# A change to a kernel

A Trainium2 kernel in Tile. Each change is traced through the code before it is run; then its result is given, and at the end why.

## The inputs

The reference program's inputs, by name, type and shape:

~~~text
L0_attn_x: float32 [8, 512, 256]
L0_attn_qkv_w: float32 [768, 256]
L0_attn_qkv_b: float32 [768]
L0_attn_w1w: float32 [64, 256]
L0_attn_w2w: float32 [64, 256]
L0_attn_r1w: float32 [64, 256]
L0_attn_r2w: float32 [64, 256]
L0_attn_memv_w: float32 [256, 256]
L0_attn_memv_b: float32 [256]
L0_attn_memg_w: float32 [16, 256]
L0_attn_memg_b: float32 [16]
L0_attn_mem_scale: float32 [16]
L0_attn_iter_mix: float32 []
L0_attn_out_w: float32 [256, 256]
L0_attn_out_b: float32 [256]
L0_attn_decay_logits: float32 [16]
L0_ffn_w1: float32 [4, 256, 1024]
L0_ffn_b1: float32 [4, 1024]
L0_ffn_w2: float32 [4, 1024, 256]
L0_ffn_b2: float32 [4, 256]
L0_ffn_wr: float32 [256, 4]
L0_ffn_br: float32 [4]
~~~

## The kernel

This version passes the check below. Parts that the changes do not touch are left out, as marked.

~~~python
from contextlib import ExitStack
import concourse.bass as bass
import concourse.tile as tile
from concourse import mybir
from concourse._compat import with_exitstack
from concourse.bass_types import dram_disjoint_views
from concourse.masks import make_identity
F32 = mybir.dt.float32
F32R = mybir.dt.float32r
BF16 = mybir.dt.bfloat16
I32 = mybir.dt.int32
AF = mybir.ActivationFunctionType
ALU = mybir.AluOpType
AX = mybir.AxisListType
PSUM = bass.MemoryType.PSUM
DRAM = bass.MemoryType.DRAM
P = 128
B, T, D, H, DH = 8, 512, 256, 16, 16
NC = T // P
KD = D // P
E, HID = 4, 1024
KH = HID // P
NL = 6
LN_EPS = 1e-5
BIG = 1e30
HUGE = 3e38
LEAST = -87.0
SCALE = DH**-0.5
NST = 4
ROW = 3 * DH
MAXROW = P - 2
VW = 32
GT = 256
ZONE = B * T + GT
G = 2 * B * T // GT + E - 1
IDLE = E * ZONE
RW = 264
R_GATE, R_ID = D, D + E
R_G, R_S, R_R, R_A, R_N = 0, 16, 32, 36, 37
L_W1, L_R1, L_W2, L_R2, L_G, L_U, L_N = 0, 96, 192, 288, 384, 400, 496
def f32(ap):
    return ap.bitcast(F32)
@with_exitstack
def tile_plucker_attention_moe(
# ... lines 45 to 64 left out
    dbg=None,
):
    nc = tc.nc
    ET = mybir.EngineType
    keep = ctx.enter_context(tc.tile_pool(name="keep", bufs=1))
    ident = keep.tile([P, P], F32, name="ident")
    make_identity(nc, ident)
    neghalf = keep.tile([P, NC], F32, name="neghalf")
# ... lines 73 to 81 left out
    with ExitStack() as sa:
        cons = sa.enter_context(tc.tile_pool(name="cons", bufs=1))
        sp_ = ExitStack()
        early = sp_.enter_context(tc.tile_pool(name="early", bufs=1, side="right"))
        px = sa.enter_context(tc.tile_pool(name="px", bufs=4))
        dr = sa.enter_context(tc.tile_pool(name="dr", bufs=2, space=DRAM))
        ps_mm = sa.enter_context(tc.tile_pool(name="ps_mm", bufs=3, space=PSUM))
        ps_s = sa.enter_context(tc.tile_pool(name="ps_s", bufs=2, space=PSUM))
        ps_t = sa.enter_context(tc.tile_pool(name="ps_t", bufs=2, space=PSUM))
# ... lines 91 to 93 left out
        xs = {}
        su = ExitStack()
        p1 = p2 = su.enter_context(tc.tile_pool(name="su", bufs=2, side="right"))
        def load_x(b):
            xs[b] = px.tile([P, NC, RW], F32, tag="x", name=f"x{b}")
# ... lines 99 to 103 left out
        def split_weight(src, n, name, eng, st=None, pool=early):
            if st is None:
                st = p2.tile([P, KD, 512], F32, tag="wst", name=f"{name}_st")
# ... lines 107 to 114 left out
        qkb_sb = early.tile([P, 4], F32, name="qkb_sb")
# ... lines 116 to 118 left out
        rowb = cons.tile([P, R_N], F32, name="rowb")
# ... lines 120 to 124 left out
        st = p2.tile([P, KD, 512], F32, tag="wst", name="wvm_st")
# ... lines 126 to 147 left out
        causal = cons.tile([P, T], BF16, name="causal")
# ... lines 149 to 160 left out
        before = cons.tile([P, P], F32, name="before")
# ... lines 162 to 172 left out
        ones_b = cons.tile([P, P], BF16, name="ones_b")
        nc.gpsimd.memset(ones_b, 1.0)
        lower = cons.tile([P, E, E], F32, name="lower")
# ... lines 176 to 178 left out
        qst = [cons.tile([P, 2, 2, T], F32R, name=f"qst{i}") for i in range(NST)]
        kst = [cons.tile([P, 2, T], F32R, name=f"kst{i}") for i in range(NST)]
# ... lines 181 to 205 left out
        cvec = cons.tile([P, D], F32, name="cvec")
# ... lines 207 to 215 left out
        al = cons.tile([P, 2], F32, name="al")
# ... lines 217 to 230 left out
        for i in range(2):
# ... lines 232 to 245 left out
            for c in range(NC):
                at = (i * NC + c) * H
# ... lines 248 to 251 left out
        def three(ps, lhs, rhs, more=False):
            n = 3 * KD
            i = 0
            for k in range(KD):
                for a, w in ((0, 0), (0, 1), (1, 0)):
                    nc.tensor.matmul(
                        ps, lhsT=lhs(a, k), rhs=rhs(w, k),
                        start=(i == 0), stop=(i == n - 1 and not more),
# ... lines 260 to 263 left out
        p2 = sa.enter_context(tc.tile_pool(name="p2", bufs=2))
        e1 = sp_.enter_context(tc.tile_pool(name="e1", bufs=1, side="right"))
        e2 = sp_.enter_context(tc.tile_pool(name="e2", bufs=2, side="right"))
        pm = sp_.enter_context(tc.tile_pool(name="pm", bufs=4, side="right"))
        po = sa.enter_context(tc.tile_pool(name="po", bufs=5))
        mems, scrs, xsps, vals = {}, {}, {}, {}
        def stack(b, g):
            at = (4 * b + g) % NST
            for r in range(2):
                rows_ = slice(64 * r, 64 * r + ROW)
                heads = slice(g % 2 * 4 + r, g % 2 * 4 + r + 3, 2)
                for dst, m in ((qst[at][rows_, :, r, :], g // 2), (kst[at][rows_], 2 + g // 2)):
# ... lines 276 to 281 stand in the diff
            for cc in range(NC // 2):
                tp = mm(f"xtp{b}_{cc}")
                for i in range(2):
                    for k in range(KD):
                        nc.tensor.transpose(
                            tp[:, k * 2 * P + i * P : k * 2 * P + (i + 1) * P],
                            xb[:, 2 * cc + i, k * P : (k + 1) * P], ident,
                        )
                def post(cc=cc, tp=tp):
# ... lines 291 to 299 stand in the diff
                    ps = mm(f"qk{b}_{m}")
                    three(
                        ps,
                        lambda a, k: wqk_s[a][:, k, m * P : (m + 1) * P],
                        lambda w, k: xsp[:, w, k, :],
# ... lines 305 to 325 stand in the diff
            pl = e1.tile([P, NC, L_N], F32, tag="pl", name=f"pl{b}")
            for c in range(NC):
                ps = mm(f"pl{b}_{c}")
                three(
                    ps[:, : L_N - L_R1],
                    lambda a, k: xsp[:, a, k, c * P : (c + 1) * P],
                    lambda w, k: wl_s[w][:, k, :],
                )
                def post(c=c, ps=ps):
                    nc.scalar.copy(pl[:, c, L_R1:], ps[:, : L_N - L_R1])
                    if c < NC - 1:
                        return
                    nc.gpsimd.memset(pl[0:1, 0, L_W1:L_R1], 0.0)
                    nc.sync.dma_start(
                        out=pl[1:P, :, L_W1:L_R1], in_=pl[0 : P - 1, :, L_U:]
                    )
                    nc.sync.dma_start(
# ... lines 343 to 351 stand in the diff
        def remember(b):
            pl = vals.pop((b, "pl"))
            a1 = pl[:, :, L_W1:L_W2].rearrange("p c (g n) -> p c g n", n=6)
            a2 = pl[:, :, L_W2:L_G].rearrange("p c (g n) -> p c g n", n=6)
            G = 2 * H
            t1 = e1.tile([P, NC, G, NL], F32, tag="t1", name=f"t1_{b}")
            t2 = e1.tile([P, NC, G, NL], F32, tag="t2", name=f"t2_{b}")
            wide = [P, NC, G, 3]
            pool = nc.gpsimd
# ... lines 361 to 366 stand in the diff
            yield
# ... lines 368 to 373 stand in the diff
            yield
# ... lines 375 to 380 stand in the diff
                    t1[:, :, H:, hi : hi + 3],
                    t2[:, :, H:, hi : hi + 3],
                    ALU.subtract,
                )
# ... lines 385 to 400 stand in the diff
            pool.tensor_tensor(
                sw, rn[:, 0, :].rearrange("p (c h) -> p c h", h=H), dec[:, 1], ALU.mult
            )
            both = [P, 2, NC, H, NL]
            lws_lrd = e1.tile(both, F32, tag="t1", name=f"lws_lrd{b}")
            lws, lrd = lws_lrd[:, 0], lws_lrd[:, 1]
            rdm_mix = e1.tile(both, F32, tag="t2", name=f"rdm_mix{b}")
            rdm, mix = rdm_mix[:, 0], rdm_mix[:, 1]
            pool.tensor_tensor(lws, lw, sw.unsqueeze(3).to_broadcast(full), ALU.mult)
            ous = {}
            def outer(c):
                ous[c] = ou = e2.tile([P, NO], F32, tag="ou", name=f"ou{b}_{c}")
                mat = [P, H, NL, NL]
                pool.tensor_tensor(
                    ou.rearrange("p (h i j) -> p h i j", h=H, i=NL),
                    lws[:, c].unsqueeze(3).to_broadcast(mat),
# ... lines 417 to 424 stand in the diff
            for c in range(NC):
                ou = ous.pop(c)
                for hf in range(2):
                    cols = slice(hf * (NO // 2), (hf + 1) * (NO // 2))
                    ps = mm(f"cum{b}_{c}_{hf}")
                    nc.tensor.matmul(
                        ps[:, : NO // 2], lhsT=before, rhs=ou[:, cols],
                        start=True, stop=(run is None),
                    )
                    if run is not None:
                        nc.tensor.matmul(
                            ps[:, : NO // 2], lhsT=ones, rhs=run[:, cols], start=False, stop=True
# ... lines 437 to 439 left out
                    if (c, hf) == (0, 1):
                        run = ou
                    if (c, hf) == (1, 0):
                        new = e1.tile([P, NO], F32, tag="run", name=f"run{b}")
                        pool.tensor_tensor(new, run, ou, ALU.add)
                    if (c, hf) == (1, 1):
                        run = new
                    if (c, hf) == (2, 1):
                        pool.tensor_tensor(run, run, ou, ALU.add)
                    def post(c=c, hf=hf, ps=ps):
                        pv = ps[:, : NO // 2].rearrange("p (h i j) -> p h i j", h=H // 2, i=NL)
                        hs = slice(hf * (H // 2), (hf + 1) * (H // 2))
                        nc.vector.tensor_tensor(
                            pv, pv,
                            lrd[:, c, hs, :].unsqueeze(2).to_broadcast([P, H // 2, NL, NL]),
                            ALU.mult,
                        )
# ... lines 457 to 488 stand in the diff
                nc.vector.scalar_tensor_tensor(
                    y, mems.pop((b, c)), gated[:, c : c + 1], y, ALU.mult, ALU.add
                )
                if c == 1:
                    yield
            yield
        def values(b):
            xsp = xsps.pop(b)
            vp = vps[b % 2]
            for c in range(NC):
                ps = mm(f"vm{b}_{c}")
                three(
                    ps,
                    lambda a, k: xsp[:, a, k, c * P : (c + 1) * P],
                    lambda w, k: wvm_s[w][:, k, :],
                    more=True,
                )
                nc.tensor.matmul(ps[:, D:], lhsT=one2, rhs=mbr, start=False, stop=True)
                def post(c=c, ps=ps):
                    nc.scalar.copy(
                        vp[:, c, :, 0:DH], ps[:, :D].rearrange("p (h d) -> p h d", d=DH)
# ... lines 510 to 515 stand in the diff
            at, p, r = (4 * b + h // 4) % NST, h % 4 // 2, h % 2
# ... lines 517 to 536 stand in the diff
                yield
# ... lines 538 to 562 stand in the diff
            at = (4 * b + g) % NST
            pts = {}
            def bank(i, heads):
                w = T if i < 2 else 2 * P
                if heads[0] == 0:
                    pts[i] = p2.tile([P, 4, w], F32, tag=f"pt{w}", name=f"pt{b}_{g}_{i}")
                st = ps_t.tile([P, T], F32, tag="t", name=f"st{b}_{g}_{i}_{heads[0]}")
# ... lines 570 to 581 stand in the diff
                    pts[i][:, heads[0] :: 2, :w][:, : len(heads)],
                    st.rearrange("p (j q) -> p j q", q=w),
                    AF.Exp, scale=SCALE,
                )
                if (i, heads) in ((0, (3,)), (1, (3,)), (2, (1, 3))):
                    for _, at0 in SHARE[i]:
                        diag = pts[i][:, :, at0 : at0 + P]
# ... lines 589 to 592 left out
            def sums(i):
                if i == 0:
                    outs[b, g, "ps"] = ps_o.tile([P, T], F32, tag="o", name=f"o{b}_{g}")
                o = outs[b, g, "ps"]
                for kc, at0 in SHARE[i]:
                    for j in range(4):
                        nc.tensor.matmul(
                            o[32 * j : 32 * j + VW, kc * P :],
                            lhsT=vps[b % 2][:, kc, 4 * g + j, :],
                            rhs=pts[i][:, j, at0 : at0 + T - kc * P],
                            start=(i == 0), stop=(i == 2),
                            tile_position=(0, 32 * j),
                        )
                if i == 2:
                    outs[b, g] = po.tile([P, T], F32, tag="oT", name=f"oT{b}_{g}")
                    nc.scalar.copy(outs[b, g], outs.pop((b, g, "ps")))
            return bank, sums
# ... lines 610 to 617 stand in the diff
                for g in range(4):
                    nc.tensor.transpose(
                        tp[:, g * P : (g + 1) * P], outs[b, g][:, c * P : (c + 1) * P], ident
                    )
                def after():
                    tv = tp.rearrange("p (h w) -> p h w", w=VW)
                    rr = p2.tile([P, H, 1], F32, tag="rr", name=f"rr{b}_{c}")
                    nc.vector.reciprocal(rr, tv[:, :, DH : DH + 1])
                    so[c] = p2.tile([P, D], F32, tag="so", name=f"so{b}_{c}")
                    nc.vector.tensor_tensor(
                        so[c].rearrange("p (h d) -> p h d", h=H), tv[:, :, :DH],
                        rr.to_broadcast([P, H, DH]), ALU.mult,
                    )
                return after
            def back(c):
                tp = mm(f"sotp{b}_{c}")
                for k in range(KD):
                    nc.tensor.transpose(
                        tp[:, k * P : (k + 1) * P], so[c][:, k * P : (k + 1) * P], ident
                    )
# ... lines 638 to 646 stand in the diff
                three(
                    ps[:, :D],
# ... lines 649 to 673 stand in the diff
            for c in range(NC):
                yield back(c)
                if c + 2 < NC:
                    yield turn(c + 2)
                if c > 0:
                    yield out_(c - 1)
            yield out_(NC - 1)
        def route(b):
            row = xs[b]
            y = row[:, :, :D]
# ... lines 684 to 694 left out
            for cc in range(NC // 2):
                if cc == 1:
                    lps = mm(f"lg{b}")
                    logits(0)
                tp = mm(f"x1tp{b}_{cc}")
                for i in range(2):
                    for k in range(KD):
                        nc.tensor.transpose(
                            tp[:, k * 2 * P + i * P : k * 2 * P + (i + 1) * P],
                            y[:, 2 * cc + i, k * P : (k + 1) * P], ident,
                        )
                def after(cc=cc, tp=tp):
                    x1T[cc] = p1.tile([P, KD, 2 * P], F32, tag="x1T", name=f"x1T{b}_{cc}")
                    nc.scalar.copy(x1T[cc], tp.rearrange("p (k t) -> p k t", k=KD))
                yield after
            nc.sync.dma_start(
                out=acc[b * T : (b + 1) * T, :].rearrange("(c p) d -> p c d", p=P), in_=y
            )
            logits(1)
# ... lines 714 to 760 stand in the diff
            nc.tensor.matmul(
# ... lines 762 to 771 stand in the diff
                nc.vector.tensor_tensor(
                    place, pps[:, : NC * E].rearrange("p (c e) -> p c e", e=E),
                    ends.unsqueeze(1).to_broadcast(few), ALU.add,
                )
                nc.vector.tensor_tensor(ends, pps[:, NC * E : n], ends, ALU.add)
                atf = p2.tile([P, 2, NC], F32, tag="atf", name=f"atf{b}")
                for k in range(2):
                    mine = p2.tile(few, F32, tag="mine", name=f"mine{b}_{k}")
                    nc.vector.scalar_tensor_tensor(
                        mine, rank, float(k), place, ALU.is_equal, ALU.mult
                    )
                    nc.vector.tensor_reduce(atf[:, k, :], mine, AX.X, ALU.add)
                nc.vector.tensor_copy(at, atf)
            yield places
            for c in range(NC):
                for k in range(2):
                    nc.gpsimd.indirect_dma_start(
                        out=ways[(b * NC + c) * 2 + k],
                        out_offset=bass.IndirectOffsetOnAxis(ap=at[:, k, c : c + 1], axis=0),
# ... lines 791 to 795 left out
        def expert_weights(pool, raws):
            w2r.append(pool.tile([P, E, 2, KH, D], F32R, name="w2r"))
            csum.append(pool.tile([P, D], F32, name="csum"))
# ... lines 799 to 803 left out
            got = {}
            def load(i):
                e, q = pieces[i]
                got[i] = raws.tile([P, n, D], F32, tag="raw", name=f"w2raw{e}_{q}")
# ... lines 808 to 815 left out
            for i, (e, q) in enumerate(pieces):
# ... lines 817 to 819 left out
                for k in range(n):
# ... lines 821 to 823 left out
                    else:
                        nc.vector.scalar_tensor_tensor(
                            part, raw[:, k, :], by, part, ALU.mult, ALU.add
                        )
                nc.vector.tensor_tensor(
                    w[:, e, 1, ms, :], raw, f32(w[:, e, 0, ms, :]), ALU.subtract
# ... lines 830 to 832 left out
                if i % 2:
                    yield
# ... lines 835 to 837 left out
                    ps[:, :D], lhsT=ones, rhs=parts[:, i, :], start=(i == 0), stop=False
                )
            nc.tensor.matmul(ps[:, :D], lhsT=ones[:E, :], rhs=bb, start=False, stop=True)
            def post():
                nc.vector.tensor_copy(cs, ps[:, :D])
            yield post
# ... lines 844 to 878 stand in the diff
        }
        def step(kind, b):
            if not 0 <= b < B:
                return
            if (kind, b) not in work:
# ... lines 884 to 890 stand in the diff
                if k in "XLVM":
                    step(k, b + 1)
# ... lines 893 to 906 stand in the diff
                        if k == "g":
# ... lines 908 to 921 stand in the diff
                q = s + LAG
                if h == 0 and b + 1 < B:
                    load_x(b + 1)
                if q % 4 == 0 and 8 <= q < 16 * B:
                    stack(q // 16, q % 16 // 4)
                if s == 16 * (B - 1) + 7:
                    sp_.close()
                    last = ctx.enter_context(
                        tc.tile_pool(name="last", bufs=1, side="right", reuse_waits="tile")
                    )
                    raws = sa.enter_context(
                        tc.tile_pool(name="raws", bufs=2, side="right", reuse_waits="tile")
                    )
                    work["W"] = expert_weights(last, raws)
                banks, sums = [], []
                w, i = divmod(s - LAG, 4)
                if 0 <= w < 4 * B:
                    if i == 0:
# ... lines 940 to 965 stand in the diff
        f1 = sb.enter_context(tc.tile_pool(name="f1", bufs=1, reuse_waits="tile"))
        f2 = sb.enter_context(tc.tile_pool(name="f2", bufs=2, reuse_waits="tile"))
        f3 = sb.enter_context(tc.tile_pool(name="f3", bufs=3, reuse_waits="tile"))
        f6 = sb.enter_context(tc.tile_pool(name="f6", bufs=6, reuse_waits="tile"))
        f8 = sb.enter_context(tc.tile_pool(name="f8", bufs=8, reuse_waits="tile"))
        ps_x = sb.enter_context(tc.tile_pool(name="ps_x", bufs=1, space=PSUM, reuse_waits="tile"))
# ... lines 972 to 976 left out
        steps = small([P, B * T // GT], "steps")
        stepi = small([P, B * T // GT], "stepi", I32)
        nc.gpsimd.iota(stepi, pattern=[[GT, B * T // GT]], base=0, channel_multiplier=0)
        nc.vector.tensor_copy(steps, stepi)
        gi = small([P, G], "gi", I32)
        nc.gpsimd.iota(gi, pattern=[[1, G]], base=0, channel_multiplier=0)
        gf = small([P, G], "gf")
# ... lines 984 to 986 left out
        TG = GT // P
# ... lines 988 to 998 left out
        for e in range(E):
            end = nc.values_load(
# ... lines 1001 to 1041 left out
        def fetch_rows(g):
# ... lines 1043 to 1045 left out
            at = nc.values_load(reg[0:1, 0, g : g + 1], engines=[ET.SP], min_val=0, max_val=IDLE)
# ... lines 1047 to 1063 left out
        def split(g, k):
            w1g, raw = group[g]["w1g"], group[g]["raw"][:, k, :]
            nc.scalar.copy(w1g[:, 0, k, :], raw)
            nc.vector.tensor_tensor(w1g[:, 1, k, :], raw, f32(w1g[:, 0, k, :]), ALU.subtract)
        def gather(g):
# ... lines 1069 to 1074 left out
            mine = f2.tile([P, TG, E], F32, tag="mine", name=f"mine{g}")
# ... lines 1076 to 1082 left out
        def turn(g):
            xg = group[g]["xg"]
            tp = ps_x.tile([P, KD, GT], F32, tag="x", name=f"xt{g}")
# ... lines 1086 to 1090 left out
            xsp = f2.tile([P, 2, KD, GT], F32R, tag="xsp", name=f"xgs{g}")
# ... lines 1092 to 1128 left out
            gr["ps", c] = ps = ps_y.tile([P, D], F32, tag="y", name=f"y{g}_{c}")
# ... lines 1130 to 1147 left out
        def finish(g):
# ... lines 1149 to 1154 left out
            st = f2.tile([P, TG, 6], F32, tag="st", name=f"st{g}")
            mv = f2.tile([P, TG, 2], F32, tag="mv", name=f"mv{g}")
# ... lines 1157 to 1160 left out
            ve = f2.tile([P, TG], F32, tag="ve", name=f"ve{g}")
            nc.vector.tensor_scalar(ve, mv[:, :, 1], LN_EPS, None, ALU.add)
            rstd = f2.tile([P, TG], F32, tag="rstd", name=f"rstd{g}")
# ... lines 1164 to 1170 left out
            first = list(ended)
# ... lines 1172 to 1274 left out
def kernel(**inputs):
# ... lines 1276 to 1279 left out
    for name, v in arrays_of(inputs).items():
        feeds[f"in_{name}"] = v
        dt = mybir.dt.from_np(v.dtype)
        args.append(nc.dram_tensor(f"in_{name}", v.shape, dt, kind="ExternalInput").ap())
    args.append(nc.dram_tensor("out_y", (B * T + GT, D), F32, kind="ExternalOutput").ap())
# ... lines 1285 to 1288 left out
~~~

## The check

Each version is built for the chip and then run in the instruction-level simulator with its race detector on. The run must end, and the outputs must be finite and agree with the reference within bounds. A version can fail by a data race, a semaphore race, a deadlock, NaN or inf, wrong values, a read of memory that it has not written, or a refusal by the build. The simulator fills memory that was never written with NaN and refuses most reads of bytes that still belong to an earlier tile. Tile gives a tile its slot at its first write; tiles of one tag take their slots in the order in which the code first writes them, while other ready work may be reordered; a deadlock over slots is found when the kernel is built.

## Change 1, to the kernel above

~~~diff
--- before.py
+++ after.py
@@ -276,6 +276,22 @@
                     nc.sync.dma_start(
                         out=f32(dst), in_=scrs[b, m][heads].rearrange("p k t -> k p t")
                     )
+        pending = []
+        def later(f, n=1):
+            pending.append([n, f])
+        def settle():
+            now = [p for p in pending if p[0] <= 1]
+            pending[:] = [[p[0] - 1, p[1]] for p in pending if p[0] > 1]
+            for _, f in now:
+                more = f()
+                if callable(more):
+                    later(more)
+        def chain(fs, n=1):
+            def one(i):
+                fs[i]()
+                if i + 1 < len(fs):
+                    later(lambda: one(i + 1), n)
+            later(lambda: one(0), n)
         def project(b):
             xb = xs[b][:, :, :D]
             xsp = xsps[b] = e1.tile([P, 2, KD, T], F32R, tag="xsp", name=f"xsp{b}")
@@ -291,9 +307,11 @@
                     cols = slice(cc * 2 * P, (cc + 1) * 2 * P)
                     tpv = tp.rearrange("p (k t) -> p k t", k=KD)
                     nc.scalar.copy(xsp[:, 0, :, cols], tpv)
-                    nc.vector.tensor_tensor(
-                        xsp[:, 1, :, cols], tpv, f32(xsp[:, 0, :, cols]), ALU.subtract
-                    )
+                    def rest():
+                        nc.vector.tensor_tensor(
+                            xsp[:, 1, :, cols], tpv, f32(xsp[:, 0, :, cols]), ALU.subtract
+                        )
+                    return rest
                 yield post
             for half in range(2):
                 for m in (half, 2 + half):
@@ -305,21 +323,21 @@
                     )
                     def post(m=m, ps=ps):
                         sp = e2.tile([P, 2, T], F32R, tag="qksp", name=f"qksp{b}_{m}")
-                        nc.scalar.activation(
-                            sp[:, 0, :], ps, AF.Identity, bias=qkb_sb[:, m : m + 1]
+                        bias = qkb_sb[:, m : m + 1]
+                        nc.scalar.activation(sp[:, 0, :], ps, AF.Identity, bias=bias)
+                        nc.scalar.activation(f32(sp[:, 1, :]), ps, AF.Identity, bias=bias)
+                        scr = scrs[b, m] = dr.tile(
+                            [8, ROW, T], F32, tag=f"scr{m}", name=f"scr{b}_{m}"
                         )
-                        nc.vector.scalar_tensor_tensor(
-                            sp[:, 1, :], ps, qkb_sb[:, m : m + 1], f32(sp[:, 0, :]),
-                            ALU.add, ALU.subtract,
-                        )
-                        scr = dr.tile([8, ROW, T], F32, tag=f"scr{m}", name=f"scr{b}_{m}")
-                        for i, a in enumerate((0, 0, 1) if m < 2 else (0, 1, 0)):
-                            nc.sync.dma_start(
-                                out=scr[:, i * DH : (i + 1) * DH, :], in_=f32(sp[:, a, :])
+                        def rest():
+                            nc.gpsimd.tensor_tensor(
+                                sp[:, 1, :], f32(sp[:, 1, :]), f32(sp[:, 0, :]), ALU.subtract
                             )
-                        scrs[b, m] = scr
-                        c = (m % 2) * 2 + m // 2
-                        nc.gpsimd.tensor_tensor(xb[:, c, :], xb[:, c, :], cvec, ALU.add)
+                            for i, a in enumerate((0, 0, 1) if m < 2 else (0, 1, 0)):
+                                nc.sync.dma_start(
+                                    out=scr[:, i * DH : (i + 1) * DH, :], in_=f32(sp[:, a, :])
+                                )
+                        return rest
                     yield post
         def lines(b):
             xsp = xsps[b]
@@ -343,9 +361,12 @@
                         out=pl[0:1, 1:NC, L_W1:L_R1], in_=pl[P - 1 : P, 0 : NC - 1, L_U:]
                     )
                     arg = vals[b, "arg"] = e2.tile([P, 2, NC, H], F32, tag="arg", name=f"arg{b}")
-                    nc.vector.tensor_tensor(
-                        arg[:, 1], pl[:, :, L_G:L_U],
-                        rowb[:, R_G : R_G + H].unsqueeze(1).to_broadcast([P, NC, H]), ALU.add,
+                    later(
+                        lambda: nc.vector.tensor_tensor(
+                            arg[:, 1], pl[:, :, L_G:L_U],
+                            rowb[:, R_G : R_G + H].unsqueeze(1).to_broadcast([P, NC, H]), ALU.add,
+                        ),
+                        2,
                     )
                 vals[b, "pl"] = pl
                 yield post
@@ -361,6 +382,7 @@
             pool.tensor_tensor(
                 t1[:, :, :, 0:3], a1[:, :, :, 0:1].to_broadcast(wide), a2[:, :, :, 1:4], ALU.mult
             )
+            yield
             pool.tensor_tensor(
                 t1[:, :, :, 3:6], a1[:, :, :, 2:5], a2[:, :, :, 3:6], ALU.mult
             )
@@ -368,6 +390,7 @@
             pool.tensor_tensor(
                 t2[:, :, :, 0:3], a1[:, :, :, 1:4], a2[:, :, :, 0:1].to_broadcast(wide), ALU.mult
             )
+            yield
             pool.tensor_tensor(
                 t2[:, :, :, 3:6], a1[:, :, :, 3:6], a2[:, :, :, 2:5], ALU.mult
             )
@@ -375,6 +398,7 @@
             lw = e1.tile([P, NC, H, NL], F32, tag="lw", name=f"lw{b}")
             lr = e1.tile([P, NC, H, NL], F32, tag="lr", name=f"lr{b}")
             pool.tensor_tensor(lw, t1[:, :, :H, :], t2[:, :, :H, :], ALU.subtract)
+            yield
             for lo, hi in ((0, 3), (3, 0)):
                 pool.tensor_tensor(
                     lr[:, :, :, lo : lo + 3],
@@ -385,16 +409,19 @@
             yield
             rn = e1.tile([P, 2, NC * H], F32, tag="rn", name=f"rn{b}")
             NO = H * NL * NL
+            sqs = []
             for i, ln in enumerate((lw, lr)):
-                sq = e2.tile([P, NO], F32, tag="ou", name=f"sq{b}_{i}")
-                sq = sq[:, : NC * H * NL].rearrange("p (c h n) -> p c h n", c=NC, h=H)
-                nc.scalar.square(sq, ln)
-                nc.vector.tensor_reduce(
-                    rn[:, i, :], sq.rearrange("p c h n -> p (c h) n"), AX.X, ALU.add
-                )
-            yield
-            nc.vector.tensor_scalar(rn, rn, 1e-24, None, ALU.max)
-            nc.vector.reciprocal(rn, rn)
+                sq = e2.tile([P, NO], F32, tag="ou", name=f"sq{b}_{i}")[:, : NC * H * NL]
+                sqs.append(sq.rearrange("p (c n) -> p c n", n=NL))
+                nc.scalar.square(sq.rearrange("p (c h n) -> p c h n", c=NC, h=H), ln)
+            chain(
+                [
+                    lambda: nc.vector.tensor_reduce(rn[:, 0, :], sqs[0], AX.X, ALU.add),
+                    lambda: nc.vector.tensor_reduce(rn[:, 1, :], sqs[1], AX.X, ALU.add),
+                    lambda: nc.vector.tensor_scalar(rn, rn, 1e-24, None, ALU.max),
+                    lambda: nc.vector.reciprocal(rn, rn),
+                ]
+            )
             yield
             full = [P, NC, H, NL]
             sw = e1.tile([P, NC, H], F32, tag="sw", name=f"sw{b}")
@@ -417,8 +444,8 @@
                     lw[:, c].unsqueeze(2).to_broadcast(mat),
                     ALU.mult,
                 )
+            yield
             outer(0)
-            yield
             pool.tensor_tensor(lrd, lr, dec[:, 0].unsqueeze(3).to_broadcast(full), ALU.mult)
             yield
             run = None
@@ -457,32 +484,43 @@
                         nc.vector.tensor_reduce(rdm[:, c, hs, :], pv, AX.X, ALU.add)
                     yield post
             flat = "p c h n -> p (c h n)"
-            nc.vector.tensor_scalar(mix, lr, al[:, 1:2], None, ALU.mult)
-            nc.vector.scalar_tensor_tensor(
-                mix.rearrange(flat), rdm.rearrange(flat), al[:, 0:1], mix.rearrange(flat),
-                ALU.mult, ALU.add,
-            )
-            pool.tensor_tensor(mix, mix, rdm, ALU.mult)
-            yield
             arg = vals.pop((b, "arg"))
             score = arg[:, 0].rearrange("p c h -> p (c h)")
-            nc.vector.tensor_reduce(score, mix.rearrange("p c h n -> p (c h) n"), AX.X, ALU.add)
-            nc.vector.tensor_tensor(score, score, rn[:, 1, :], ALU.mult)
             each = [P, NC, H]
-            nc.vector.tensor_tensor(
-                arg[:, 0], arg[:, 0],
-                rowb[:, R_S : R_S + H].unsqueeze(1).to_broadcast(each), ALU.mult,
-            )
-            nc.vector.tensor_scalar(arg, arg, LEAST, None, ALU.max)
-            nc.scalar.activation(arg, arg, AF.Exp, scale=-1.0)
-            yield
-            nc.vector.tensor_scalar(arg, arg, 1.0, None, ALU.add)
             sg = e1.tile(each, F32, tag="sg", name=f"sg{b}")
-            nc.vector.tensor_tensor(sg, arg[:, 0], arg[:, 1], ALU.mult)
-            nc.vector.reciprocal(sg, sg)
             gated = e2.tile([P, NC], F32, tag="gated", name=f"gated{b}")
-            nc.vector.tensor_reduce(gated, sg, AX.X, ALU.add)
-            nc.vector.tensor_scalar(gated, gated, 1.0 / H, None, ALU.mult)
+            nc.vector.tensor_scalar(mix, lr, al[:, 1:2], None, ALU.mult)
+            chain(
+                [
+                    lambda: nc.vector.scalar_tensor_tensor(
+                        mix.rearrange(flat), rdm.rearrange(flat), al[:, 0:1], mix.rearrange(flat),
+                        ALU.mult, ALU.add,
+                    ),
+                    lambda: pool.tensor_tensor(mix, mix, rdm, ALU.mult),
+                ]
+            )
+            yield
+            chain(
+                [
+                    lambda: nc.vector.tensor_reduce(
+                        score, mix.rearrange("p c h n -> p (c h) n"), AX.X, ALU.add
+                    ),
+                    lambda: nc.vector.tensor_tensor(score, score, rn[:, 1, :], ALU.mult),
+                    lambda: nc.vector.tensor_tensor(
+                        arg[:, 0], arg[:, 0],
+                        rowb[:, R_S : R_S + H].unsqueeze(1).to_broadcast(each), ALU.mult,
+                    ),
+                    lambda: nc.vector.tensor_scalar(arg, arg, LEAST, None, ALU.max),
+                    lambda: None,
+                    lambda: nc.scalar.activation(arg, arg, AF.Exp, scale=-1.0),
+                    lambda: None,
+                    lambda: nc.vector.tensor_scalar(arg, arg, 1.0, None, ALU.add),
+                    lambda: nc.vector.tensor_tensor(sg, arg[:, 0], arg[:, 1], ALU.mult),
+                    lambda: nc.vector.reciprocal(sg, sg),
+                    lambda: nc.vector.tensor_reduce(gated, sg, AX.X, ALU.add),
+                    lambda: nc.vector.tensor_scalar(gated, gated, 1.0 / H, None, ALU.mult),
+                ]
+            )
             yield
             for c in range(NC):
                 y = xs[b][:, c, :D]
@@ -510,6 +548,8 @@
                     )
                     mems[b, c] = pm.tile([P, D], F32, tag="mem", name=f"mem{b}_{c}")
                     nc.scalar.copy(mems[b, c], ps[:, D:])
+                    at = xs[b][:, c, :D]
+                    nc.gpsimd.tensor_tensor(at, at, cvec, ALU.add)
                 yield post
         lows = {}
         def scores(b, h):
@@ -517,20 +557,21 @@
             if h % 4 == 0:
                 lows[b, h // 4] = p2.tile([P, 4, NC], F32, tag="low", name=f"low{b}_{h // 4}")
             low = lows[b, h // 4]
-            for blocks in (((0, 2 * P), (1, 2 * P)), ((2, 3 * P),), ((3, T),)):
+            for blocks in (((0, 0), (1, P)), ((2, 0),), ((3, 0),)):
                 ps = ps_s.tile([P, T], F32, tag="s", name=f"s{b}_{h}_{blocks[0][0]}")
-                for i, (c, w) in enumerate(blocks):
+                for c, at0 in blocks:
+                    n = (c + 1) * P
                     nc.tensor.matmul(
-                        ps[:, i * w : (i + 1) * w],
+                        ps[:, at0 : at0 + n],
                         lhsT=qst[at][:MAXROW, p, r, c * P : (c + 1) * P],
-                        rhs=kst[at][:MAXROW, p, :w],
+                        rhs=kst[at][:MAXROW, p, :n],
                         start=True, stop=True,
                     )
-                for i, (c, w) in enumerate(blocks):
+                for c, at0 in blocks:
                     n = (c + 1) * P
                     junk = p2.tile([P, T], BF16, tag="junk", name=f"junk{b}_{h}_{c}")
                     nc.vector.tensor_tensor_reduce(
-                        out=junk[:, :n], in0=ps[:, i * w : i * w + n], in1=causal[:, T - n :],
+                        out=junk[:, :n], in0=ps[:, at0 : at0 + n], in1=causal[:, T - n :],
                         scale=-1.0, scalar=HUGE, op0=ALU.add, op1=ALU.min,
                         accum_out=low[:, h % 4, c : c + 1],
                     )
@@ -538,25 +579,23 @@
         def greatest(b, g):
             at = (4 * b + g) % NST
             low = lows.pop((b, g))
-            ls = p2.tile([P, 4, 2, NC], F32R, tag="ls", name=f"ls{b}_{g}")
-            nc.vector.tensor_copy(ls[:, :, 0, :], low)
-            nc.vector.tensor_tensor(ls[:, :, 1, :], low, f32(ls[:, :, 0, :]), ALU.subtract)
+            ls = p2.tile([P, 2, 4, NC], F32R, tag="ls", name=f"ls{b}_{g}")
+            nc.vector.tensor_copy(ls[:, 0], low)
+            nc.vector.tensor_tensor(ls[:, 1], low, f32(ls[:, 0]), ALU.subtract)
             yield
             tp = mm(f"lst{b}_{g}")
             nc.tensor.transpose(
-                tp[:32, :P], f32(ls).rearrange("p h s c -> p (h s c)"), ident
+                tp[:32, :P], f32(ls).rearrange("p s h c -> p (s h c)"), ident
             )
             def post():
                 lt = p2.tile([32, P], F32R, tag="lt", name=f"lt{b}_{g}")
                 nc.scalar.copy(lt, tp[:32, :P])
-                for j in range(4):
-                    nc.sync.dma_start(
-                        out=f32(qst[at][MAXROW:, j // 2, j % 2, :]),
-                        in_=f32(lt[8 * j : 8 * j + 8, :]),
-                    )
+                nc.sync.dma_start(
+                    out=f32(qst[at][MAXROW:]).rearrange("s i j t -> s (i j t)"), in_=f32(lt)
+                )
             yield post
         outs = {}
-        SHARE = (((0, 0),), ((3, 3 * P), (1, 0)), ((2, 0),))
+        SHARE = (((0, 0),), ((1, 0), (3, 3 * P)), ((2, 0),))
         BANKS = [(i, heads) for i in range(2) for heads in ((0,), (1,), (2,), (3,))]
         BANKS += [(2, (0, 2)), (2, (1, 3))]
         def weigh(b, g):
@@ -570,12 +609,11 @@
                 for k, j in enumerate(heads):
                     for kc, at0 in SHARE[i]:
                         p, r = j // 2, j % 2
-                        n = max(T - kc * P, 2 * P)
-                        end = k * w + at0 + T - kc * P
+                        first = k * w + at0
                         nc.tensor.matmul(
-                            st[:, end - n : end],
+                            st[:, first : first + T - kc * P],
                             lhsT=kst[at][:, p, kc * P : (kc + 1) * P],
-                            rhs=qst[at][:, p, r, T - n :],
+                            rhs=qst[at][:, p, r, kc * P :],
                             start=True, stop=True,
                         )
                 nc.scalar.activation(
@@ -610,8 +648,7 @@
         def post(b):
             row = xs[b]
             y = row[:, :, :D]
-            st = p2.tile([P, NC, 6], F32, tag="ln_st", name=f"ln_st{b}")
-            mv = p2.tile([P, NC, 2], F32, tag="ln_mv", name=f"ln_mv{b}")
+            mv = p2.tile([P, 3, NC], F32, tag="ln_mv", name=f"ln_mv{b}")
             so, ss = {}, {}
             def turn(c):
                 tp = mm(f"otp{b}_{c}")
@@ -638,9 +675,11 @@
                 def after():
                     ss[c] = p2.tile([P, 2, D], F32R, tag="ss", name=f"ss{b}_{c}")
                     nc.scalar.copy(ss[c][:, 0, :], tp[:, :D])
-                    nc.vector.tensor_tensor(
-                        ss[c][:, 1, :], tp[:, :D], f32(ss[c][:, 0, :]), ALU.subtract
-                    )
+                    def rest():
+                        nc.vector.tensor_tensor(
+                            ss[c][:, 1, :], tp[:, :D], f32(ss[c][:, 0, :]), ALU.subtract
+                        )
+                    return rest
                 return after
             def out_(c):
                 ps = mm(f"op{b}_{c}")
@@ -649,25 +688,41 @@
                     lambda a, k: ss[c][:, a, k * P : (k + 1) * P],
                     lambda w, k: wo_s[w][:, k, :],
                 )
+                two = slice(c - 1, c + 1)
                 def after():
-                    nc.vector.tensor_tensor(y[:, c, :], ps[:, :D], y[:, c, :], ALU.add)
-                    nc.vector.bn_stats(st[:, c, :], y[:, c, :])
-                    nc.vector.bn_aggr(mv[:, c, :], st[:, c, :])
-                    return norm if c % 2 else None
-                def norm():
-                    two = slice(c - 1, c + 1)
-                    ve = p2.tile([P, 2], F32, tag="ln_ve", name=f"ln_ve{b}_{c}")
-                    nc.vector.tensor_scalar(ve, mv[:, two, 1], LN_EPS, None, ALU.add)
-                    rstd = p2.tile([P, 2], F32, tag="ln_rstd", name=f"ln_rstd{b}_{c}")
-                    nc.gpsimd.tensor_tensor(rstd, ve, neghalf[:, :2], ALU.pow)
-                    def apply():
-                        for i in range(2):
-                            at = y[:, c - 1 + i, :]
-                            nc.vector.tensor_scalar(
-                                at, at, mv[:, c - 1 + i, 0:1], rstd[:, i : i + 1],
-                                ALU.subtract, ALU.mult,
-                            )
-                    return apply
+                    nc.vector.tensor_tensor_reduce(
+                        out=y[:, c, :], in0=ps[:, :D], in1=y[:, c, :], scale=1.0, scalar=0.0,
+                        op0=ALU.add, op1=ALU.add, accum_out=mv[:, 0, c : c + 1],
+                    )
+                    later(mean, 2) if c % 2 else None
+                def mean():
+                    nc.vector.tensor_scalar(mv[:, 0, two], mv[:, 0, two], -1.0 / D, None, ALU.mult)
+                    later(squares, 2)
+                def squares():
+                    for i in (c - 1, c):
+                        sq = p2.tile([P, D], BF16, tag="sq", name=f"sqy{b}_{i}")
+                        nc.scalar.activation(
+                            sq, y[:, i, :], AF.Square, bias=mv[:, 0, i : i + 1],
+                            accum_out=mv[:, 1, i : i + 1],
+                        )
+                    later(scale, 2)
+                def scale():
+                    nc.vector.tensor_scalar(
+                        mv[:, 1, two], mv[:, 1, two], 1.0 / D, LN_EPS, ALU.mult, ALU.add
+                    )
+                    later(power, 2)
+                def power():
+                    nc.gpsimd.tensor_tensor(mv[:, 1, two], mv[:, 1, two], neghalf[:, :2], ALU.pow)
+                    later(shift, 2)
+                def shift():
+                    nc.vector.tensor_tensor(mv[:, 2, two], mv[:, 0, two], mv[:, 1, two], ALU.mult)
+                    later(apply, 2)
+                def apply():
+                    for i in (c - 1, c):
+                        nc.scalar.activation(
+                            y[:, i, :], y[:, i, :], AF.Identity,
+                            bias=mv[:, 2, i : i + 1], scale=mv[:, 1, i : i + 1],
+                        )
                 return after
             yield turn(0)
             yield turn(1)
@@ -714,47 +769,53 @@
             few = [P, NC, E]
             rank = p2.tile(few, F32, tag="rank", name=f"rank{b}")
             sel = p2.tile([P, NC + 1, E], BF16, tag="sel", name=f"sel{b}")
-            cum = p2.tile([P, NC + 1, E], BF16, tag="cum", name=f"cum{b}")
+            lg = p2.tile(few, F32, tag="lg", name=f"lg{b}")
+            pair = [P, NC, E, E]
+            gt = p2.tile(pair, F32, tag="gt", name=f"gt{b}")
+            eq = p2.tile(pair, F32, tag="eq", name=f"eq{b}")
+            top = p2.tile([P, NC], F32, tag="top", name=f"top{b}")
+            mine, other = lg.unsqueeze(3).to_broadcast(pair), lg.unsqueeze(2).to_broadcast(pair)
             def choose():
-                lg = p2.tile(few, F32, tag="lg", name=f"lg{b}")
                 nc.vector.tensor_tensor(
                     lg, lps[:, : NC * E].rearrange("p (c e) -> p c e", e=E),
                     rowb[:, R_R : R_R + E].unsqueeze(1).to_broadcast(few), ALU.add,
                 )
-                pair = [P, NC, E, E]
-                mine, other = lg.unsqueeze(3).to_broadcast(pair), lg.unsqueeze(2).to_broadcast(pair)
-                gt = p2.tile(pair, F32, tag="gt", name=f"gt{b}")
-                eq = p2.tile(pair, F32, tag="eq", name=f"eq{b}")
-                nc.vector.tensor_tensor(gt, other, mine, ALU.is_gt)
-                nc.vector.tensor_tensor(eq, other, mine, ALU.is_equal)
-                nc.vector.tensor_tensor(
-                    eq, eq, lower.unsqueeze(1).to_broadcast(pair), ALU.mult
-                )
-                nc.vector.tensor_tensor(gt, gt, eq, ALU.add)
-                nc.vector.tensor_reduce(rank, gt, AX.X, ALU.add)
-                nc.vector.tensor_scalar(sel[:, :NC, :], rank, 1.5, None, ALU.is_lt)
                 nc.vector.memset(sel[:, NC, :], 0.0)
-                nc.vector.memset(cum[:, 0, :], 0.0)
-                for c in range(NC):
-                    nc.vector.tensor_tensor(cum[:, c + 1, :], cum[:, c, :], sel[:, c, :], ALU.add)
-                top = p2.tile([P, NC], F32, tag="top", name=f"top{b}")
-                nc.vector.tensor_reduce(top, lg, AX.X, ALU.max)
-                nc.vector.tensor_tensor(lg, lg, top.unsqueeze(2).to_broadcast(few), ALU.subtract)
-                nc.scalar.activation(lg, lg, AF.Exp)
                 nc.gpsimd.memset(row[:, :, R_ID + 1 :], 0.0)
                 nc.gpsimd.iota(
                     row[:, :, R_ID : R_ID + 1].bitcast(I32), pattern=[[P, NC], [0, 1]],
                     base=b * T, channel_multiplier=1,
                 )
-                def gates():
-                    nc.vector.tensor_tensor(lg, lg, sel[:, :NC, :], ALU.mult)
-                    nc.vector.tensor_reduce(top, lg, AX.X, ALU.add)
-                    nc.vector.reciprocal(top, top)
-                    got = row[:, :, R_GATE : R_GATE + E]
-                    nc.vector.tensor_tensor(got, lg, top.unsqueeze(2).to_broadcast(few), ALU.mult)
-                    if dbg is not None:
-                        nc.sync.dma_start(out=dbg[b], in_=got)
+                return choose2
+            def choose2():
+                nc.vector.tensor_tensor(gt, other, mine, ALU.is_gt)
+                nc.vector.tensor_tensor(eq, other, mine, ALU.is_equal)
+                nc.vector.tensor_reduce(top, lg, AX.X, ALU.max)
+                return choose3
+            def choose3():
+                nc.vector.tensor_tensor(
+                    eq, eq, lower.unsqueeze(1).to_broadcast(pair), ALU.mult
+                )
+                nc.vector.tensor_tensor(lg, lg, top.unsqueeze(2).to_broadcast(few), ALU.subtract)
+                return choose4
+            def choose4():
+                nc.scalar.activation(lg, lg, AF.Exp)
+                nc.vector.tensor_tensor(gt, gt, eq, ALU.add)
+                return choose5
+            def choose5():
+                nc.vector.tensor_reduce(rank, gt, AX.X, ALU.add)
+                nc.vector.tensor_scalar(sel[:, :NC, :], rank, 1.5, None, ALU.is_lt)
                 return gates
+            def gates():
+                nc.vector.tensor_tensor(lg, lg, sel[:, :NC, :], ALU.mult)
+                nc.vector.tensor_reduce(top, lg, AX.X, ALU.add)
+                return gates2
+            def gates2():
+                nc.vector.reciprocal(top, top)
+                got = row[:, :, R_GATE : R_GATE + E]
+                nc.vector.tensor_tensor(got, lg, top.unsqueeze(2).to_broadcast(few), ALU.mult)
+                if dbg is not None:
+                    nc.sync.dma_start(out=dbg[b], in_=got)
             yield choose
             pps = mm(f"place{b}")
             n = (NC + 1) * E
@@ -762,10 +823,12 @@
                 pps[:, :n], lhsT=before_b, rhs=sel.rearrange("p c e -> p (c e)"),
                 start=True, stop=False,
             )
-            nc.tensor.matmul(
-                pps[:, :n], lhsT=ones_b, rhs=cum.rearrange("p c e -> p (c e)"),
-                start=False, stop=True,
-            )
+            for c in range(NC):
+                nc.tensor.matmul(
+                    pps[:, (c + 1) * E : n].rearrange("p (c e) -> p c e", e=E),
+                    lhsT=ones_b, rhs=sel[:, c : c + 1, :].to_broadcast([P, NC - c, E]),
+                    start=False, stop=(c == NC - 1),
+                )
             at = p2.tile([P, 2, NC], I32, tag="at", name=f"at{b}")
             def places():
                 place = p2.tile(few, F32, tag="place", name=f"place{b}")
@@ -844,35 +907,27 @@
         LAG = 6
         END = 16 * B + LAG + 4
         PLAN = """
-            gX G,m r
-            X m r,r
-            X,m r r
-            X,m r r
-            gX,m G r,m
-            X r,m L
-            L,m L,m L
-            L,m O OW
-            gV GO OW
-            VM OW OW
-            V,M OW O
-            V,M OW OW
-            gO,M G OW,M
-            MW R MW
-            MW R MW
-            M R,W M
+            gX m G,R
+            X m m
+            L,R m r
+            m L,r X
+            g,m L,r X,G
+            L X,r -
+            X m,r M
+            m,r M V,W
+            g,O,M O G,V,W,M
+            O O,M O,r,W
+            O,M V,W O
+            O,M O O,W
+            g,M O,r G,O,W
+            M V,W M
+            M R M,W
+            M,W - R,W
         """
         PLAN = [
-            [[k for k in place if k != ","] for place in line.split()]
+            [[k for k in place if k not in ",-"] for place in line.split()]
             for line in PLAN.strip().splitlines()
         ]
-        pending = []
-        def settle():
-            now = list(pending)
-            pending.clear()
-            for f in now:
-                more = f()
-                if more is not None:
-                    pending.append(more)
         work = {}
         made = {
             "X": project, "L": lines, "V": values, "M": remember, "O": post, "R": route
@@ -884,7 +939,7 @@
                 work[kind, b] = made[kind](b)
             f = next(work[kind, b], None)
             if f is not None:
-                pending.append(f)
+                later(f)
         def aux(names, b, h):
             settle()
             for k in names:
@@ -893,14 +948,14 @@
                 elif k == "m":
                     step("M", b)
                 elif k in "OR":
-                    step(k, b - 1)
+                    step(k, b - (2 if k == "R" and h < 8 else 1))
                 elif k == "r":
                     step("R", b - 2)
                 elif k == "W":
                     if "W" in work:
                         f = next(work["W"], None)
                         if f is not None:
-                            pending.append(f)
+                            later(f)
                 elif k in "gG":
                     q = 4 * b + h // 4 - 1
                     if 0 <= q < 4 * B:
@@ -908,14 +963,13 @@
                             work["G", q] = greatest(q // 4, q % 4)
                         f = next(work["G", q])
                         if f is not None:
-                            pending.append(f)
+                            later(f)
         with tc.manual_schedule(engines={ET.PE, ET.Activation, ET.DVE, ET.Pool}):
-            for k in "X,X,X,X,L,L,L,L,X,X,V,V,V,V,M,M,M,M,M,M,M,M,M,M,M".split(","):
-                aux(k, -1, 0)
-                if k == "X" and (0, 2) in scrs and (0, 0) not in work:
-                    work[0, 0] = True
+            for k in "X X - L X L X L L S X X V V M M V M M V M M M M M M M M M".split():
+                if k == "S":
                     stack(0, 0)
                     stack(0, 1)
+                aux(k.strip("-S"), -1, 0)
             turns = {}
             for s in range(END):
                 b, h = divmod(s, 16)
@@ -940,26 +994,25 @@
                         turns[w] = weigh(w // 4, w % 4)
                     for bank in BANKS[(0, 3, 6, 8)[i] : (3, 6, 8, 10)[i]]:
                         banks.append((turns[w][0], bank))
-                    if i == 2:
+                    if i == 3:
                         sums.append((turns[w][1], 0))
-                    if i == 3:
-                        sums.append((turns[w][1], 1))
-                if i == 0 and 0 <= w - 1 < 4 * B:
-                    sums.append((turns.pop(w - 1)[1], 2))
+                if i < 2 and 0 <= w - 1 < 4 * B:
+                    sums.append((turns[w - 1][1], 1 + i))
                 tri = scores(b, h) if b < B else iter(())
                 for j in range(3):
+                    settle()
                     if j < len(banks):
                         banks[j][0](*banks[j][1])
                     next(tri, None)
-                    if j == 2 and i != 0 or j == 0 and i == 0:
+                    if j == 1:
                         for f, a in sums:
                             f(a)
                     aux(PLAN[h][j], b, h)
             settle()
             for k in "W" * 20:
                 aux(k, B, 0)
-            for k in "OOOOOOOOOOOO......RRRR...RRRRRRRR":
-                aux(k.replace(".", ""), B, 0)
+            for k in "OOOOOOOOOOOO........RRR.......R.RRRRRRRR":
+                aux(k.replace(".", ""), B, 15)
             settle()
     w2r, csum = w2r[0], csum[0]
     with ExitStack() as sb:
~~~

### Trace

1. Hunks in order.
- `later`/`settle`/`chain` replace the flat `pending` list.
- `project`: the subtractions and the scratch DMAs move into `rest`. The low half is now built on Pool from a second activation.
- `lines`: the gate add is delayed by 2.
- `remember`: three yields are added, the `rn` maths becomes a 4-link chain, `outer(0)` moves behind its yield, and the score maths becomes two chains.
- `values`: takes over the `cvec` add.
- `scores`, `greatest`, `SHARE`, `weigh`: narrower matmuls, `ls` laid out as (s h c), and one DMA for `lt`.
- `post`: LN goes through `mv` [P,3,NC] with delayed links.
- `route`: `choose` is split into stages, and `cum` becomes broadcast matmuls.
- PLAN, the prologue string, the sums timing and the tail string are new. `R` means b-2 when `h < 8`.

2. Settle rate. Each main-loop place calls `settle()` and then `aux`, which settles again, so there are two per place. The prologue and the tail have one per `aux`.

3. Does `stack` read scratch that is already written? The six X steps are at h0, h1, h3, h4, h5 and h6. `stack(b+1,0)` is at h10, g1 at h14, g2 at the next h2 and g3 at h6. In the prologue the fourth X is the 7th entry, its post runs at the 8th and its `rest` at the 9th, and `S` is the 10th. Closed by `stack(0, 0)` standing after that.

4. Attention geometry. For share 1, kc=1 fills 0:384 and kc=3 fills 384:512. For share 2, each head fills 256 columns. Scores: c=0 at 0:128 and c=1 at 128:384. All fit one bank, and every column that is read is written.

5. Slots of `pt512` (2 bufs). `sums(0)` of turn w is at i=3, before turn w+1 writes its share 0. `sums(1)` runs at i=0, and turn w+1 opens share 1 at i=1. `sums(2)` at i=1 precedes the next `sums(0)` at i=3, so `o` is free. No slot cycle appears.

6. `lt`: 32 rows in order (s, h, c), each 128 wide, go into two partitions of 2048 elements (i j t). The flattened orders agree, since h = 2i+j and t = 128c+p.

7. Route matmuls. The first has `start=True` over all 20 columns. Then c adds to columns (c+1)*4:20, with 4, 3, 2 and 1 groups. These are the same prefix sums as `cum`. The `sel` write is in `choose5`: R#3 is at h0 j2, so `choose5` falls in h1 j2, and R#4 is at h2 j0. The tail gives seven dots for it. Ordered.

8. LN links: the last O is at h12 j2, `after` runs at the first settle of h13 j0, and six links of 2 put `apply` in h15 j0. R#2, which reads chunks 2 and 3, is at h15 j2. This holds, and the signs agree (mean is stored negated, shift = -mean*rstd).

9. `remember`, steps counted: t1a, t1b, t2a, t2b, lw, lr, squares+chain (#7), sw and lws (#8), outer(0) and lrd (#9), eight cum (#10 to #17), mix (#18), score chain (#19), two chunks (#20), last two (#21). PLAN has 8 `m` and 13 `M`, which is 21. The prologue has 13.

10. Is `rn` finished when #8 reads it? In steady state #7 is at h11 j0 and #8 at h12 j0, six settles for four links. In the prologue the last nine entries are M#5 to M#13, adjacent. Between #7 and #8 only one settle runs, so only `tensor_reduce(rn[:, 0, :], ...)` is emitted. Then `pool.tensor_tensor(sw, rn[:, 0, :]..., dec[:, 1], ALU.mult)` reads the squared norm, not its reciprocal. The bytes are written and Tile orders the accesses by program order, so batch 0 gets finite, wrong write weights.

11. Score chain: #19 at h4 j0, twelve links end at the second settle of h6 j0, and #20 is at h6 j1. `gated` is ready.

12. Step #21 on batch 7 is at h7 j0, yet `sp_.close()` runs at the head of `s == 16 * (B - 1) + 7`. The step then reads `mems` and `gated` from closed pools. In the earlier plan the visible yields make 20, and #20 was at h6 j1, before the close. Whether the builder refuses a late access or simply makes the release depend on it is not shown.

13. R steps. Visible yields: two transposes, `choose`, `places`, then eight indirect DMAs. Lines 791 to 795 are left out, so a yield per DMA is not printed. The tail's 3+1+8 and the old plan's 9+3 both make 12, which fits one per DMA. The new PLAN has R at h0, h2, h14, h15 and r at h2, h3, h4, h5, h6, h7, h9, h12, also 12.

14. Does every batch reach the twelfth? Batch q takes #1 and #2 in block q+1 (h14, h15) and the rest in block q+2. For q=0 the twelfth is at block 2, h12. For q=6 the block is 8. `END = 16 * B + LAG + 4` = 138, so s ends at 137, which is h=9. Batch 6 gets 2+2+7 = 11.

15. Does the tail supply it? `aux(k, B, 15)` with k=R makes `step("R", b-1)`, batch 7. No `r` follows. The generator of batch 6 is left before its twelfth step. With one DMA per step, `ways[(6 * NC + 3) * 2 + 1]` is never written: the second-expert rows of 128 tokens. The old plan had its last `r` at h5, inside the 10 trailing slots.

16. Consequence. `sel` of batch 6 is already counted in `ends`, so the later phase fetches those rows as real. They carry the gates and the int32 id at `R_ID`. DRAM never written holds NaN, and an id read from it is no valid row. Any initialisation of that buffer would be in unseen lines.

17. Weighing. Two faults follow from counts: step 10 gives wrong values in batch 0, seen only at the final comparison, and steps 14 to 16 give a read of unwritten rows in the expert phase, met earlier. Step 12 is a possible build-time refusal. Most likely the run stops on never-written row data, with finite wrong values as the runner-up.

Verdict before the run: it reads memory that it has not written, or goes out of bounds (chance of passing: 4 in 100).

### Result

The version produced NaN or inf.

~~~text
NonfiniteError: rdm_mix0_486 has 48316 nonfinite elements, 98.29915364583334%
~~~

## Trying a fix

Step 10: `rdm_mix0` is batch 0, and 48316 / 98.299% gives 49152 elements, one half of the tile. Squared norms in `sw` likely overflow `mix * rdm`. Three idle entries before #8 finish `rn`. The same miscounting in steps 15 and 12 is mended with `r` and a later close.

~~~diff
--- before.py
+++ after.py
@@ -966,5 +966,5 @@
                             later(f)
         with tc.manual_schedule(engines={ET.PE, ET.Activation, ET.DVE, ET.Pool}):
-            for k in "X X - L X L X L L S X X V V M M V M M V M M M M M M M M M".split():
+            for k in "X X - L X L X L L S X X V V M M V M M V M M M - - - M M M M M M".split():
                 if k == "S":
                     stack(0, 0)
@@ -979,5 +979,5 @@
                 if q % 4 == 0 and 8 <= q < 16 * B:
                     stack(q // 16, q % 16 // 4)
-                if s == 16 * (B - 1) + 7:
+                if s == 16 * (B - 1) + 8:
                     sp_.close()
                     last = ctx.enter_context(
@@ -1012,5 +1012,5 @@
             for k in "W" * 20:
                 aux(k, B, 0)
-            for k in "OOOOOOOOOOOO........RRR.......R.RRRRRRRR":
+            for k in "OOOOOOOOOOOOr.......RRR.......R.RRRRRRRR":
                 aux(k.replace(".", ""), B, 15)
             settle()
~~~

The fourth settle after #7 emits the reciprocal just before #8 reads `rn`. `M` still occurs thirteen times. The tail keeps its length, and `r` gives batch 6 its twelfth route step. Closing one slot later lets #21 finish and drops one `W`, which the twenty tail entries likely cover. The overflow is inferred from magnitudes, since no input scale is printed; another source of nonfinite values is the main risk. Chance of passing: 66 in 100.

The patched version passed the check.

The order of the code now puts all four links on `rn` before `sw`, and the pass agrees with that; the patched version was not run on a chip. That the nonfinite values arise by overflow in `mix * rdm` remains inferred: neither the message nor the pass shows which operation made them. The patch cures that fault and keeps the chains. The `r` and the later close were not tested alone. The `r` rests on a guess at left-out lines. "the same miscounting" is unproven for step 12: the failing version was built with that order.

## Why change 1 failed

The rule is in the code: `chain` emits one link per `settle()`, and dependencies follow the emitted order, so a reader emitted too early is ordered before the links it needs. Four links need four settles; three `-` entries and the settle of the next `aux` supply them. Before the change, max and reciprocal stood directly in the generator ahead of `sw`. A chip would use the same wrong factor (not run).

The trace in hindsight. The forecast missed: it put the `ways` rows first, although step 10 had found the real cause. Step 10 is right that the norm is read too early, but its "finite, wrong write weights" stops short: the effect becomes nonfinite further on. Step 17 is false: the fault is not "seen only at the final comparison", and the expert-phase read is not "met earlier"; batch 0 stops the run first.

The eleven R steps of batch 6 in steps 14 and 15 recount correctly, and the patched version's `r` calls `step("R", b - 2)` with b = B and supplies the twelfth; its effect alone is not run. One yield per indirect DMA and unfilled `ways`, in steps 13, 15 and 16, rested on left-out lines. Of step 12's doubt, the refusal by the build is settled: the failing version was built and reached simulation. The patched version does not show whether the late access does harm, since it closes one slot later.

To carry over. When straight-line maths becomes a chain that advances one link per settle, count the settles between the queueing step and the first reader in the prologue, the steady plan and the tail separately.
